# A change to a kernel

A Trainium2 kernel in raw Bass. Each change is traced through the code before it is run; then its result is given, and at the end why.

## The inputs

From the reference program:

~~~python
kernel_name = 'mk_gnn_ffn_d2_gnn_r32_cc86c4'
~~~

The reference program's inputs, by name, type and shape:

~~~text
x: float32 [256, 512]
src: int32 [4352]
dst: int32 [4352]
edge_attr_512: float32 [4352, 512]
L0_gnn_W: float32 [512, 512]
L0_gnn_b: float32 [512]
L0_gnn_diffusion_weights: float32 [4]
L0_ffn_Wr: float32 [512, 4]
L0_ffn_br: float32 [4]
L0_ffn_Wgate: float32 [4, 512, 4]
L0_ffn_bgate: float32 [4, 4]
L0_ffn_W1: float32 [16, 512, 64]
L0_ffn_W3: float32 [16, 512, 64]
L0_ffn_W2: float32 [16, 64, 512]
L1_gnn_path_coeffs: float32 [64]
L1_gnn_path_indices: int32 [64, 3]
L1_ffn_controller: float32 [512, 16, 4]
L1_ffn_f1: float32 [512, 16, 4, 32]
L1_ffn_f2: float32 [16, 4, 32, 512]
~~~

## The kernel

This version passes the check below. Parts that the changes do not touch are left out, as marked.

~~~python
import concourse.bass as bass
from concourse import mybir
from contextlib import ExitStack
def graph_and_experts(nc, x, src, dst, edge, gnn_w, gnn_b, diff_w, wr, br, wgate, bgate,
                      w1, w3, w2, coef, paths, ctrl, f1, f2, out):
    F32, BF16, I32 = mybir.dt.float32, mybir.dt.bfloat16, mybir.dt.int32
    ALU, ACT, AX = mybir.AluOpType, mybir.ActivationFunctionType, mybir.AxisListType
    P = 128
    N, D = x.shape
    H = N // P
    KC = D // P
    E = src.shape[0]
    T = E // P
    NP = coef.shape[0]
    U = 32
    NS = D // U
    G = wr.shape[1]
    EX = wgate.shape[1]
    HC = w2.shape[0] // P
    STEPS = diff_w.shape[0] - 1
    TG = 16
    NG = N // TG
    ES = ctrl.shape[1]
    FC = f2.shape[0] // P
    EQ = ES // FC
    FE = P // EQ
    PH = P // TG
    BLOCKS = [10, 14, 10]
    FIRST = [0, 10, 24]
    KEPT = [5, 5, 4]
    PT = 4
    SB = (NS * U).bit_length() - 1
    PG = 16
    NB = len(BLOCKS)
    QT = -(-T // 4)
    BMAX = max(BLOCKS)
    LATE = FIRST[2]
    SLOTS = 7
    DR = 2
    assert sum(BLOCKS) == T and STEPS == 3
    with ExitStack() as ctx:
        def sb(name, shape, dt=F32):
            return ctx.enter_context(nc.sbuf_tensor(name, shape, dt))
        def sem(name):
            return ctx.enter_context(nc.semaphore(name))
        psum = ctx.enter_context(nc.psum_tensor("psum", [P, 8 * 512], F32))
        bank = [psum[:, i * 512:(i + 1) * 512] for i in range(8)]
        def path_sums(k):
            return psum[:, bass.ds(k * PT + 4 * 512, PT * U)]
# ... lines 50 to 56 left out
        xparts = sb("xparts", [P, 3, H, D], BF16)
        ident = sb("ident", [P, P])
        iota_b = sb("iota_b", [P, N], BF16)
        node_id = sb("node_id", [P, H])
# ... lines 61 to 70 left out
        def carve(base, dt_size=4):
            at = [0]
            flat = base
            def take(shape, dt=F32):
                n = 1
                for s in shape:
                    n *= s
                words = n if dt != BF16 else (n + 1) // 2
                v = flat[:, at[0]:at[0] + words]
                at[0] += words
                assert at[0] <= flat.shape[1], (at[0], flat.shape)
                if dt != F32:
                    v = v.bitcast(dt)
                names = "abcd"[:len(shape)]
                if len(shape) > 1:
                    v = v.rearrange(f"p ({' '.join(names)}) -> p {' '.join(names)}",
                                    **{c: s for c, s in zip(names, shape)})
                return v
            return take
        take = carve(big[:, :])
        w_sb = take([KC, D])
        w1_sb = take([KC, w1.shape[1]])
        w3_sb = take([KC, w3.shape[1]])
        w2_sb = take([HC, D])
        src_oh = take([T, N], BF16)
# ... lines 96 to 98 left out
        take = carve(big[:, :])
# ... lines 100 to 104 left out
        take = carve(late)
        xnT = take([KC, N])
        bias_b = take([D])
        eye = take([H, N])
        adj = take([H, N])
        cur = take([H, D])
        cmat = take([H, N])
        link_b = take([H, N], BF16)
        rsum = take([H, 1])
        rinv = take([H, 1])
        w0sum = take([H, 1])
        series, series2 = (xparts[:, k].rearrange("p h d -> p (h d)").bitcast(F32).rearrange("p (h n) -> p h n", h=H)
                           for k in range(2))
        src_bc = carve(small)([T * P], BF16)
        take = carve(late)
        take([KC, N])
        hT = take([HC, N])
        gate = [take([N]), take([N])]
        twT = take([N])
        spread = take([HC * P])
        src_b = take([T], BF16)
        ident_b = take([P], BF16)
        dw_b = take([STEPS + 1])
        route_bias = take([G + EX])
        tw_sb = take([H * EX])
        w_cat = take([KC, G + EX])
        take = carve(edges[:, 0:LATE, :].rearrange("p t f -> p (t f)"))
        f1_sb = take([KC, f1.shape[1]])
        f2_lo = take([6, D])
        ctrl_sb = take([KC, ES])
        f2_hi = carve(late)([FC - 6, D])
        take = carve(big[:, :])
        xnT2 = take([KC, N])
        logit = take([N])
        tie = take([N])
        top = take([NG])
        permT = take([N])
        permT_b = take([N], BF16)
        select = take([FC * P], BF16)
        group_of = take([PH])
        perm_bd = take([H, PH, ES])
        yT = take([KC, ES, NG])
        perm_f = take([FC, N])
        inner = take([FC, NG])
        z = take([FC, N])
        def load_words(engine, words, n):
            regs = [engine.alloc_register(f"{engine.engine.name}_word{i}") for i in range(n, n + PG)]
            engine.load(regs, path_w[0:1, n % NP:n % NP + PG])
            for i, r in enumerate(regs):
                words[n + i] = engine.snap(r, donate=True, min_val=0, max_val=2 ** (3 * SB) - 1)
        def column(words, n, k):
            v = words[n]
            if k:
                v = v // 2 ** (SB * k)
            if k < 2:
                v = v % 2 ** SB
            return nc.s_assert_within(v, 0, (NS - 1) * U,
                                      skip_runtime_bounds_check_because="segment numbers are below the segments")
        def scatter_order(b):
            tiles = [FIRST[b] + i % BLOCKS[b] for i in range(KEPT[b], KEPT[b] + BLOCKS[b])]
            return [(FIRST[b] + i, t) for i, t in enumerate(tiles)]
        def gather_bank(t):
            return bank[(0, 1, 2, 4, 5, 6, 7, 3)[t % 8]] if t < BLOCKS[0] else bank[0]
        def copied_before(t):
            return (min(t, BLOCKS[0]) + 1) // 2 + max(t - BLOCKS[0], 0)
        def sum_banks(b):
            return [4, 5, 6, 7] + [1] * (KEPT[b] - PT)
        def banks_before(b):
            return sum(len(sum_banks(i)) for i in range(b))
        def perm_bank(j):
            return bank[6 + j % 2] if j < 4 else bank[j - 4]
        def f2_sb(c):
            return f2_lo[:, c, :] if c < 6 else f2_hi[:, c - 6, :]
        x_in, idx_in, w_in, w1_in, w3_in, w2_in = (sem(n) for n in
                                                   ("x_in", "idx_in", "w_in", "w1_in", "w3_in", "w2_in"))
        edge_in = [sem(f"edge_in{b}") for b in range(NB)]
        ctrl_in, f1_in, f2_in, f2b_in, small_in, stored = (sem(n) for n in ("ctrl_in", "f1_in", "f2_in", "f2b_in", "small_in", "stored"))
        bias_in, path_in, packed = sem("bias_in"), sem("path_in"), sem("packed")
        made = sem("made")
        const = sem("const")
        chain = sem("chain")
        var_ready, root_ready = sem("var_ready"), sem("root_ready")
        xn_ready, xnT_ps, xnT_ready = sem("xn_ready"), sem("xnT_ps"), sem("xnT_ready")
        idx_ready, onehot = sem("idx_ready"), sem("onehot")
        h_ps, h_ready = sem("h_ps"), sem("h_ready")
        bc_ps, bc_copied, src_made = sem("bc_ps"), sem("bc_copied"), sem("src_made")
        cnt_ps, link_ready, sym_ps, adj_ready = (sem(n) for n in ("cnt_ps", "link_ready", "sym_ps", "adj_ready"))
        cmat_ready, s2_ps, s3_ps, series_ready, series2_ready = (
            sem(n) for n in ("cmat_ready", "s2_ps", "s3_ps", "series_ready", "series2_ready"))
        diff_ps, relu_done = sem("diff_ps"), sem("relu_done")
        logit_ps, route_in, exp_done, tw_ready, twT_ps, twT_ready = (
            sem(n) for n in ("logit_ps", "route_in", "exp_done", "tw_ready", "twT_ps", "twT_ready"))
        up_ps, gated, hid, tw_ps, hid_w, down_ps, x2_ready = (
            sem(n) for n in ("up_ps", "gated", "hid", "tw_ps", "hid_w", "down_ps", "x2_ready"))
        part_a, part_r, parts_ready = sem("part_a"), sem("part_r"), sem("parts_ready")
        gat_ps, gathered, gathered_odd = sem("gat_ps"), sem("gathered"), sem("gathered_odd")
        cleared, mults, sums, psums = sem("cleared"), sem("mults"), sem("sums"), sem("psums")
        block_ps, block_out = sem("block_ps"), sem("block_out")
        dst_made, scattered, x3_ready = sem("dst_made"), sem("scattered"), sem("x3_ready")
        half_done = sem("half_done")
        lg_ps, perm_ready, pt_ps, bd_ready, y_ps, y_even = (
            sem(n) for n in ("lg_ps", "perm_ready", "pt_ps", "bd_ready", "y_ps", "y_even"))
        y_odd = sem("y_odd")
        pf_ps, pf_ready, in_ps, in_low, in_high, z_ready, res_ps, fin = (
            sem(n) for n in ("pf_ps", "pf_ready", "in_ps", "in_low", "in_high", "z_ready", "res_ps", "fin"))
        sel_ready = sem("sel_ready")
        block = ctx.enter_context(nc.Block())
        def halves(ap):
            return ap.rearrange("(h p) f -> p h f", p=P)
        def rows(ap):
            return ap.rearrange("(c p) n -> p c n", p=P)
        edge_v = edge.rearrange("(p t) f -> p t f", p=P)
        @block.sync
        def _(sp):
            sp.dma_start(idx_i[:, 0], src.rearrange("(p t) -> p t", p=P)).then_inc(idx_in, 16)
            sp.dma_start(idx_i[:, 1], dst.rearrange("(p t) -> p t", p=P)).then_inc(idx_in, 16)
            sp.dma_start(xs[:], halves(x)).then_inc(x_in, 16)
            sp.dma_start(bias_b, gnn_b.rearrange("(o n) -> o n", o=1).broadcast_to([P, D])).then_inc(bias_in, 16)
            sp.dma_start(dw_b, diff_w.rearrange("(o n) -> o n", o=1).broadcast_to([P, STEPS + 1])).then_inc(bias_in, 16)
            sp.dma_start(w_sb, rows(gnn_w)).then_inc(w_in, 16)
            sp.dma_start(w1_sb, rows(w1)).then_inc(w1_in, 16)
            sp.dma_start(w3_sb, rows(w3)).then_inc(w3_in, 16)
            sp.dma_start(w2_sb, rows(w2)).then_inc(w2_in, 16)
            for b in range(NB - 1):
                t = FIRST[b]
                sp.dma_start(edges[:, t:t + BLOCKS[b], :], edge_v[:, t:t + BLOCKS[b], :]).then_inc(edge_in[b], 16)
            sp.wait_ge(x2_ready, H)
            sp.dma_start(edges[:, LATE:T, :], edge_v[:, LATE:T, :]).then_inc(edge_in[NB - 1], 16)
            sp.wait_ge(mults, NP * (NB - 1))
            sp.dma_start(ctrl_sb, rows(ctrl)).then_inc(ctrl_in, 16)
            sp.dma_start(f1_sb, rows(f1)).then_inc(f1_in, 16)
            sp.dma_start(f2_lo, rows(f2)[:, 0:6, :]).then_inc(f2_in, 16)
            sp.wait_ge(mults, NP * NB)
            sp.dma_start(f2_hi, rows(f2)[:, 6:FC, :]).then_inc(f2b_in, 16)
            for h in range(H):
                sp.wait_ge(fin, h + 1)
                sp.dma_start(halves(out)[:, h, :], xs[:, h, :]).then_inc(stored, 16)
            sp.wait_ge(stored, 16 * H)
        @block.gpsimd
        def _(pool):
            def eye_of(ap, base, made_at):
                pool.wait_ge(made, made_at)
                return nc.gpsimd.affine_select(out=ap, in_=ap, compare_op=ALU.not_equal, fill=1.0, base=base,
                                               pattern=[[-1, ap.shape[-1]]], channel_multiplier=1)
            nc.gpsimd.memset(ident[:], 0.0).then_inc(made, 1)
            nc.gpsimd.memset(ident_b, 0.0).then_inc(made, 1)
            nc.gpsimd.memset(eye, 0.0).then_inc(made, 1)
# ... lines 252 to 256 left out
            nc.gpsimd.memset(eps[:], 1e-5).then_inc(const, 1)
            eye_of(ident[:], 0, 1).then_inc(const, 1)
            eye_of(ident_b, 0, 2).then_inc(const, 1)
            for h in range(H):
# ... lines 261 to 267 left out
            def clear(b):
                if b == 0:
                    pool.wait_ge(x2_ready, H)
                if b >= 2:
                    pool.wait_ge(scattered, FIRST[b - 1])
                nc.gpsimd.memset(rest_sums[b], 0.0).then_inc(cleared, 1)
# ... lines 274 to 283 left out
            pool.wait_ge(x3_ready, H)
            nc.gpsimd.memset(select[0:ES, :], 0.0).then_inc(made, 1)
            nc.gpsimd.memset(group_of, 1.0).then_inc(made, 1)
            nc.gpsimd.iota(tie[0:ES, :].rearrange("p (g t) -> p g t", t=TG), pattern=[[0, NG], [1, TG]], base=0,
                           channel_multiplier=0, allow_small_or_imprecise_dtypes=True).then_inc(sel_ready, 1)
            pool.wait_ge(made, 6)
# ... lines 290 to 292 left out
            nc.gpsimd.affine_select(out=group_of, in_=group_of, compare_op=ALU.is_ge, fill=0.0, base=TG - 1,
                                    pattern=[[TG, PH]], channel_multiplier=-1).then_inc(sel_ready, 1)
            se_v = select[0:ES, :].rearrange("k (e j) -> k e j", e=ES)
            nc.gpsimd.affine_select(out=se_v, in_=se_v, compare_op=ALU.not_equal, fill=1.0, base=0,
                                    pattern=[[-1, ES], [0, FE]], channel_multiplier=1).then_inc(sel_ready, 1)
        @block.scalar
        def _(act):
            act.dma_start(route_bias[:, 0:G], br.rearrange("(o n) -> o n", o=1).broadcast_to([P, G])).then_inc(small_in, 16)
            act.dma_start(route_bias[:, G:], bgate.rearrange("(o n) -> o n", o=1).broadcast_to([P, EX])).then_inc(small_in, 16)
            act.dma_start(w_cat[:, :, 0:G], rows(wr)).then_inc(small_in, 16)
            act.dma_start(w_cat[:, :, G:], rows(wgate)).then_inc(small_in, 16)
            act.dma_start(coef_b[:], coef.rearrange("(o n) -> o n", o=1).broadcast_to([P, NP])).then_inc(small_in, 16)
            act.dma_start(path_i, paths.rearrange("(o n) k -> o n k", o=1)).then_inc(path_in, 16)
            def root_of_variance(n, h):
                act.wait_ge(var_ready, H * n + h + 1)
                nc.scalar.activation(root[:, h:h + 1], mv[:, h, 1:2], ACT.Sqrt, bias=eps[:]).then_inc(root_ready, 1)
            def copy_xnT(stage, to):
                act.wait_ge(xnT_ps, 2 * stage + 1)
                nc.scalar.activation(to[:, 0:2, :].rearrange("p c n -> p (c n)"), bank[0], ACT.Copy)\
                    .then_inc(xnT_ready, 1)
            act.wait_ge(const, 4)
            def copy_broadcast(lo, hi):
                for q in range(lo, hi):
                    n = min(4, T - 4 * q) * P
                    act.wait_ge(bc_ps, q + 1)
                    nc.scalar.activation(src_bc[:, q * 512:q * 512 + n], bank[6 + q % 2][:, 0:n], ACT.Copy)\
                        .then_inc(bc_copied, 1)
            nc.scalar.activation(root[:, H:H + 1], eps[:], ACT.Sqrt)
# ... lines 321 to 324 left out
            copy_xnT(0, xnT)
            act.wait_ge(xnT_ps, 2)
            nc.scalar.activation(xnT[:, 2:4, :].rearrange("p c n -> p (c n)"), bank[1], ACT.Copy).then_inc(xnT_ready, 1)
            act.wait_ge(xnT_ready, 2)
            for h in range(H):
                act.wait_ge(diff_ps, h + 1)
                nc.scalar.activation(xn[:, h, :], bank[6 + h], ACT.Relu, scale=rinv[:, h, :]).then_inc(relu_done, 1)
            for h in range(H):
                root_of_variance(1, h)
            copy_xnT(1, xnT)
            act.wait_ge(route_in, 1)
            nc.scalar.activation(small[:, 0:40], small[:, 0:40], ACT.Exp).then_inc(exp_done, 1)
            for c in range(HC):
                act.wait_ge(up_ps, c + 1)
                if c >= 2:
                    act.wait_ge(hid, c - 1)
                nc.scalar.activation(gate[c % 2], bank[2 + c % 4][:, 0:N], ACT.Silu).then_inc(gated, 1)
            nc.scalar.activation(root[:, H:H + 1], eps[:], ACT.Sqrt)
            for h in range(H):
                root_of_variance(2, h)
                act.wait_ge(xn_ready, 2 * H + h + 1)
                nc.scalar.activation(xparts[:, 0, h, :], xn[:, h, :], ACT.Copy).then_inc(part_a, 1)
                act.wait_ge(part_r, 2 * h + 1)
                nc.scalar.activation(xparts[:, 1, h, :], xn[:, h, :], ACT.Copy).then_inc(part_a, 1)
            def copy_gathered(b):
                for t in range(FIRST[b], FIRST[b] + BLOCKS[b], 1 if b else 2):
                    act.wait_ge(gat_ps, t + 1)
                    if b >= 2 and t == FIRST[b]:
                        act.wait_ge(mults, NP * (b - 1))
                    nc.scalar.activation(x1g[b % 2][:, t - FIRST[b], :], gather_bank(t), ACT.Copy).then_inc(gathered, 1)
            copy_gathered(0)
            for b in range(NB):
                if b + 1 < NB:
                    copy_gathered(b + 1)
                if b >= 2:
                    act.wait_ge(scattered, FIRST[b - 1])
                for i, q in enumerate(sum_banks(b)):
                    act.wait_ge(block_ps, banks_before(b) + i + 1)
                    if i < PT:
                        nc.scalar.activation(
                            kept_sums[b][:, 0:PT, i * P:(i + 1) * P].rearrange("p t (k u) -> p k t u", u=U),
                            bank[q].rearrange("p (k t u) -> p k t u", t=PT, u=U), ACT.Copy).then_inc(block_out, 1)
                    else:
                        nc.scalar.activation(kept_sums[b][:, i, :], bank[q], ACT.Copy).then_inc(block_out, 1)
            for h in range(H):
                root_of_variance(3, h)
            copy_xnT(2, xnT2)
            def copy_perm(lo, hi):
                for j in range(lo, hi):
                    act.wait_ge(pf_ps, j + 1)
                    nc.scalar.activation(perm_f[:, 2 * j:2 * j + 2, :].rearrange("p c n -> p (c n)"), perm_bank(j),
                                         ACT.Copy).then_inc(pf_ready, 1)
            copy_perm(0, 2)
            for i in range(0, 2 * KC, 2):
                act.wait_ge(y_ps, i + 1)
                nc.scalar.activation(yT[:, i // 2, :, 0:PH].rearrange("p e g -> p g e"),
                                     bank[i % 4].rearrange("p (g e) -> p g e", e=ES), ACT.Copy).then_inc(y_even, 1)
            copy_perm(2, 4)
            for k in range(2):
                act.wait_ge(in_ps, k + 1)
                for q in range(2):
                    nc.scalar.activation(
                        inner[FE * q:FE * (q + 1), 8 * k:8 * k + 8, :],
                        bank[4 + k][FE * q:FE * (q + 1), :].rearrange("p (c e g) -> p c e g", e=EQ, g=NG)[:, :, q, :],
                        ACT.Relu).then_inc(in_low, 1)
                if k == 0:
                    copy_perm(4, FC // 2)
        @block.vector
        def _(dve):
            links = [0]
            lns = [0]
            def link(ins):
                links[0] += 1
                ins.then_inc(chain, 1)
                dve.wait_ge(chain, links[0])
            def variance(h):
                link(nc.vector.bn_stats(out=stats[:, h, :], in_=xs[:, h, :]))
                nc.vector.bn_aggr(out=mv[:, h, :], in_=stats[:, h, :]).then_inc(var_ready, 1)
            def normalise(h):
                lns[0] += 1
                dve.wait_ge(root_ready, lns[0])
                link(nc.vector.reciprocal(rstd[:, h:h + 1], root[:, h:h + 1]))
                nc.vector.tensor_scalar(xn[:, h, :], xs[:, h, :], mv[:, h, 0:1], rstd[:, h:h + 1],
                                        ALU.subtract, ALU.mult).then_inc(xn_ready, 1)
            def copy_xnT(stage, to):
                dve.wait_ge(xnT_ps, 2 * stage + 2)
                nc.vector.tensor_copy(to[:, 2:4, :].rearrange("p c n -> p (c n)"), bank[1]).then_inc(xnT_ready, 1)
            def one_hots(lo, hi):
                for t in range(lo, hi):
                    nc.vector.tensor_scalar(src_oh[:, t, :], iota_b[:], idx_f[:, 0, t:t + 1], None, ALU.is_equal)\
                        .then_inc(onehot, 1)
                    nc.vector.tensor_scalar(dst_ohb[:, t, :], iota_b[:], idx_f[:, 1, t:t + 1], None, ALU.is_equal)\
                        .then_inc(onehot, 1)
# ... lines 418 to 431 left out
            link(nc.vector.scalar_tensor_tensor(out=pw, in0=path_i[:, :, 2:3], scalar=float(NS * U), in1=path_i[:, :, 1:2],
                                                op0=ALU.mult, op1=ALU.add))
            link(nc.vector.scalar_tensor_tensor(out=pw, in0=pw, scalar=float(NS * U), in1=path_i[:, :, 0:1],
                                                op0=ALU.mult, op1=ALU.add))
            nc.vector.tensor_scalar(pw, pw, float(U), None, ALU.mult).then_inc(packed, 1)
            for h in range(H):
                dve.wait_ge(cnt_ps, 1)
                nc.vector.tensor_scalar(link_b[:, h, :], bank[4 + h][:, 0:N], 0.5, None, ALU.is_gt).then_inc(link_ready, 1)
            def src_one_hots(lo, hi):
                for q in range(lo, hi):
                    n = min(4, T - 4 * q) * P
                    dve.wait_ge(bc_copied, q + 1)
                    for h in range(H):
                        nc.vector.tensor_scalar(src_t[:, h, q * 512:q * 512 + n], src_bc[:, q * 512:q * 512 + n],
                                                node_id[:, h:h + 1], None, ALU.is_equal).then_inc(src_made, 1)
            dve.wait_ge(bias_in, 32)
            dve.wait_ge(sym_ps, 1)
            for h in range(H):
                last = nc.vector.scalar_tensor_tensor(out=adj[:, h, :], in0=bank[0][:, h * N:(h + 1) * N], scalar=0.5,
                                                      in1=eye[:, h, :], op0=ALU.is_gt, op1=ALU.add,
                                                      accum_out=rsum[:, h, :])
                last.then_inc(adj_ready, 1)
# ... lines 454 to 456 left out
            for h in range(H):
                nc.vector.tensor_scalar(cmat[:, h, :], adj[:, h, :], rinv[:, h, :], None, ALU.mult).then_inc(cmat_ready, 1)
            nc.vector.tensor_scalar(series2, adj, dw_b[:, 2:3], None, ALU.mult).then_inc(chain, 1)
            nc.vector.tensor_scalar(series, adj, dw_b[:, 1:2], None, ALU.mult).then_inc(chain, 1)
            nc.vector.tensor_scalar(w0sum, rsum, dw_b[:, 0:1], None, ALU.mult).then_inc(chain, 1)
            links[0] += 3
            dve.wait_ge(chain, links[0])
            for h in range(H):
                link(nc.vector.scalar_tensor_tensor(out=series[:, h, :], in0=eye[:, h, :], scalar=w0sum[:, h, :],
                                                    in1=series[:, h, :], op0=ALU.mult, op1=ALU.add))
            src_one_hots(0, 1)
            dve.wait_ge(h_ps, 1)
            nc.vector.tensor_tensor(cur[:, 0, :], bank[2], bias_b, ALU.add).then_inc(h_ready, 1)
            dve.wait_ge(s2_ps, 1)
            for h in range(H):
                nc.vector.scalar_tensor_tensor(out=series2[:, h, :], in0=bank[1][:, h * N:(h + 1) * N], scalar=dw_b[:, 3:4],
                                               in1=series2[:, h, :], op0=ALU.mult, op1=ALU.add).then_inc(series2_ready, 1)
            dve.wait_ge(h_ps, 2)
            nc.vector.tensor_tensor(cur[:, 1, :], bank[3], bias_b, ALU.add).then_inc(h_ready, 1)
            src_one_hots(1, 3)
            dve.wait_ge(s3_ps, 1)
            for h in range(H):
                nc.vector.tensor_tensor(series[:, h, :], series[:, h, :], bank[4][:, h * N:(h + 1) * N], ALU.add)\
                    .then_inc(series_ready, 1)
            src_one_hots(3, QT)
# ... lines 482 to 489 left out
            R = H * (1 + G)
            sm = [0]
            def room(n):
                v = small[:, sm[0]:sm[0] + n]
                sm[0] += n
                return v
# ... lines 496 to 508 left out
            def pairs():
                return room(R * G * G).rearrange("p (r i j) -> p r i j", i=G, j=G)
# ... lines 511 to 520 left out
            link(nc.vector.tensor_tensor(
                eq.rearrange("p r i j -> p r (i j)"), eq.rearrange("p r i j -> p r (i j)"),
                low.rearrange("p (o i) j -> p o (i j)", o=1).broadcast_to([P, R, G * G]), ALU.mult))
            link(nc.vector.tensor_tensor(gt, gt, eq, ALU.add))
            rank = room(R * G).rearrange("p (r k) -> p r k", k=G)
            link(nc.vector.tensor_reduce(rank.rearrange("p r (k o) -> p r k o", o=1), gt, AX.X, ALU.add))
            first, second = (room(R * G).rearrange("p (r k) -> p r k", k=G) for _ in range(2))
            s1, s2, keep = (room(R).rearrange("p (r o) -> p r o", o=1) for _ in range(3))
            link(nc.vector.scalar_tensor_tensor(out=first, in0=rank, scalar=0.0, in1=p2, op0=ALU.is_equal, op1=ALU.mult))
            link(nc.vector.scalar_tensor_tensor(out=second, in0=rank, scalar=1.0, in1=p2, op0=ALU.is_equal, op1=ALU.mult))
            link(nc.vector.tensor_reduce(s1, first, AX.X, ALU.add))
            link(nc.vector.tensor_reduce(s2, second, AX.X, ALU.add))
            link(nc.vector.tensor_tensor(keep, s1, s2, ALU.add))
            link(nc.vector.tensor_scalar(keep, keep, 0.9, None, ALU.is_le))
            link(nc.vector.tensor_tensor(s2, s2, keep, ALU.mult))
            link(nc.vector.tensor_tensor(second, second, keep.broadcast_to([P, R, G]), ALU.mult))
            link(nc.vector.tensor_tensor(first, first, second, ALU.add))
            link(nc.vector.scalar_tensor_tensor(out=s1, in0=s1, scalar=1e-9, in1=s2, op0=ALU.add, op1=ALU.add))
            link(nc.vector.reciprocal(s1, s1))
            link(nc.vector.tensor_tensor(first, first, s1.broadcast_to([P, R, G]), ALU.mult))
            tw = tw_sb.rearrange("p (h g k) -> p h g k", h=H, g=G)
            fh = first.rearrange("p (h r) k -> p h r k", h=H)
            for h in range(H):
                nc.vector.scalar_tensor_tensor(
                    out=tw[:, h], in0=fh[:, h, 0, :].rearrange("p (k o) -> p k o", o=1).broadcast_to([P, G, G]),
                    scalar=float(G) ** -0.5, in1=fh[:, h, 1:, :], op0=ALU.mult, op1=ALU.mult).then_inc(tw_ready, 1)
            def hidden(c):
                dve.wait_ge(gated, c + 1)
                nc.vector.tensor_tensor(hT[:, c, :], gate[c % 2], bank[2 + c % 4][:, N:2 * N], ALU.mult).then_inc(hid, 1)
            for c in range(HC):
                if c == 2:
# ... lines 552 to 554 left out
                for j in {5: (0,), 6: (1,), 7: (2, 3)}.get(c, ()):
                    dve.wait_ge(tw_ps, j + 1)
                    dve.wait_ge(hid, 2 * j + 2)
                    v = hT[:, 2 * j:2 * j + 2, :].rearrange("p c n -> p (c n)")
                    nc.vector.tensor_tensor(v, v, bank[(0, 1, 6, 7)[j]], ALU.mult).then_inc(hid_w, 1)
            for h in range(H):
                dve.wait_ge(down_ps, h + 1)
                nc.vector.tensor_tensor(xs[:, h, :], xs[:, h, :], bank[2 + h], ALU.add).then_inc(x2_ready, 1)
                dve.wait_ge(x2_ready, h + 1)
                variance(h)
# ... lines 565 to 578 left out
            for b in range(NB):
# ... lines 580 to 584 left out
                def multiply(p):
                    i1, i2 = column(words, p0 + p, 0), column(words, p0 + p, 1)
                    if p0 + p >= SLOTS:
                        dve.wait_ge(psums, p0 + p + 1 - SLOTS)
                    nc.vector.scalar_tensor_tensor(
                        out=prod[:, (p0 + p) % SLOTS, 0:tiles], in0=xg[:, 0:tiles, bass.ds(i1, U)], scalar=coef_b[:, p:p + 1],
                        in1=edges[:, FIRST[b]:FIRST[b] + tiles, bass.ds(i2, U)],
                        op0=ALU.mult, op1=ALU.mult).then_inc(mults, 1)
                def add(p):
                    to = column(words, p0 + p, 2)
                    if p == 0:
                        dve.wait_ge(mults, p0 + p + 1)
                    if p0 + p:
                        dve.wait_ge(sums, p0 + p)
                    v = es[:, :, bass.ds(to, U)]
                    nc.vector.tensor_tensor(v, v, prod[:, (p0 + p) % SLOTS, KEPT[b]:tiles], ALU.add).then_inc(sums, 1)
                multiply(0)
                for p in range(NP):
                    if p + 1 < NP:
                        multiply(p + 1)
                    if p % PG == 4 and (b, p) < (NB - 1, NP - PG):
                        load_words(dve, words, p0 + (p // PG + 1) * PG)
                    add(p)
            for h in range(H):
                dve.wait_ge(half_done, h + 1)
                nc.vector.tensor_tensor(xs[:, h, :], xs[:, h, :], bank[2 + h], ALU.add).then_inc(x3_ready, 1)
                if h:
                    normalise(h - 1)
                dve.wait_ge(x3_ready, h + 1)
                variance(h)
            normalise(H - 1)
            copy_xnT(2, xnT2)
            dve.wait_ge(sel_ready, 4)
            dve.wait_ge(lg_ps, 1)
            link(nc.vector.scalar_tensor_tensor(out=logit[0:ES, :], in0=tie[0:ES, :], scalar=1e-6 / (TG - 1),
                                                in1=bank[4][0:ES, 0:N], op0=ALU.mult, op1=ALU.add))
            lg = logit[0:ES, :].rearrange("p (g t) -> p g t", t=TG)
            tp = top[0:ES, :].rearrange("p (g o) -> p g o", o=1)
            link(nc.vector.tensor_reduce(tp, lg, AX.X, ALU.max))
            link(nc.vector.tensor_tensor(permT[0:ES, :].rearrange("p (g t) -> p g t", t=TG), lg,
                                         tp.broadcast_to([ES, NG, TG]), ALU.is_equal))
            nc.vector.tensor_copy(permT_b[0:ES, :], permT[0:ES, :]).then_inc(perm_ready, 1)
            for h in range(H):
                dve.wait_ge(pt_ps, H)
                nc.vector.tensor_tensor(
                    perm_bd[:, h], bank[5][:, h * ES:(h + 1) * ES].rearrange("p (o e) -> p o e", o=1).broadcast_to([P, PH, ES]),
                    group_of.rearrange("p (g o) -> p g o", o=1).broadcast_to([P, PH, ES]), ALU.mult).then_inc(bd_ready, 1)
            for i in range(1, 2 * KC, 2):
                dve.wait_ge(y_ps, i + 1)
                nc.vector.tensor_copy(yT[:, i // 2, :, PH:].rearrange("p e g -> p g e"),
                                      bank[i % 4].rearrange("p (g e) -> p g e", e=ES)).then_inc(y_odd, 1)
            for k in range(2):
                dve.wait_ge(in_ps, k + 1)
                for q in range(2, EQ):
                    nc.vector.tensor_scalar(
                        inner[FE * q:FE * (q + 1), 8 * k:8 * k + 8, :],
                        bank[4 + k][FE * q:FE * (q + 1), :].rearrange("p (c e g) -> p c e g", e=EQ, g=NG)[:, :, q, :],
                        0.0, None, ALU.max).then_inc(in_high, 1)
                dve.wait_ge(in_low, 2 * (k + 1))
                dve.wait_ge(in_high, 2 * (k + 1))
                for j in range(k * FC // 4, (k + 1) * FC // 4):
                    dve.wait_ge(pf_ready, j + 1)
                    nc.vector.tensor_tensor(
                        z[:, 2 * j:2 * j + 2, :].rearrange("p c (g t) -> p (c g) t", t=TG),
                        perm_f[:, 2 * j:2 * j + 2, :].rearrange("p c (g t) -> p (c g) t", t=TG),
                        inner[:, 2 * j:2 * j + 2, :].rearrange("p c (g o) -> p (c g) o", o=1).broadcast_to([P, 2 * NG, TG]),
                        ALU.mult).then_inc(z_ready, 1)
            for h in range(H):
                dve.wait_ge(res_ps, h + 1)
                nc.vector.tensor_tensor(xs[:, h, :], xs[:, h, :], bank[6 + h], ALU.add).then_inc(fin, 1)
        @block.tensor
        def _(pe):
            mm = nc.tensor.matmul
            def keep_warm(to, n):
                for _ in range(n):
                    mm(to[:, 0:N], zero_b[:], iota_b[:], start=True, stop=True)
            def transpose_xn(stage):
                for h in range(H):
                    if stage:
                        keep_warm(bank[5], ((34, 6), (18, 12))[stage - 1][h])
                    pe.wait_ge(xn_ready, H * (stage if stage < 2 else 3) + h + 1)
                    for kc in range(KC):
                        last = nc.tensor.transpose(bank[kc // 2][:, (kc % 2) * N + h * P:(kc % 2) * N + (h + 1) * P],
                                                   xn[:, h, kc * P:(kc + 1) * P], ident[:])
                        if h == H - 1 and kc % 2 == 1:
                            last.then_inc(xnT_ps, 1)
                if stage:
                    keep_warm(bank[5], 8)
                pe.wait_ge(xnT_ready, 2 * (stage + 1))
            pe.wait_ge(const, 4 + 2 + H)
            pe.wait_ge(idx_ready, 2)
            def broadcast(q):
                if q >= 2:
                    pe.wait_ge(bc_copied, q - 1)
                for t in range(4 * q, min(4 * q + 4, T)):
                    last = mm(bank[6 + q % 2][:, (t % 4) * P:(t % 4 + 1) * P], src_b[:, t:t + 1].broadcast_to([P, P]),
                              ident_b, start=True, stop=True)
                last.then_inc(bc_ps, 1)
            def count(lo, hi):
                for t in range(lo, hi):
                    pe.wait_ge(onehot, 2 * (t + 1))
                    for h in range(H):
                        last = mm(bank[4 + h][:, 0:N], src_oh[:, t, h * P:(h + 1) * P], dst_ohb[:, t, :],
                                  start=t == 0, stop=t == T - 1)
                if hi == T:
                    last.then_inc(cnt_ps, 1)
# ... lines 691 to 698 left out
            def project(h):
                for kc in range(KC):
                    last = mm(bank[2 + h], xnT[:, kc, h * P:(h + 1) * P], w_sb[:, kc, :], start=kc == 0, stop=kc == KC - 1)
                last.then_inc(h_ps, 1)
            def square(to, left, right, done, ready):
                for h in range(H):
                    for c in range(H):
                        if ready is not None:
                            pe.wait_ge(ready, c + 1)
                        last = mm(to[:, h * N:(h + 1) * N], left[:, c, h * P:(h + 1) * P], right[:, c, :],
                                  start=c == 0, stop=c == H - 1)
                last.then_inc(done, 1)
# ... lines 711 to 714 left out
            for h in range(H):
                for c in range(H):
                    o = bank[0][:, h * N + c * P:h * N + (c + 1) * P]
                    mm(o, ident_b, link_b[:, h, c * P:(c + 1) * P], start=True, stop=False)
                    last = mm(o, link_b[:, c, h * P:(h + 1) * P], ident_b, start=False, stop=True)
            last.then_inc(sym_ps, 1)
            project(1)
# ... lines 722 to 739 left out
            for c in range(HC):
                if c >= 4:
                    pe.wait_ge(hid, c - 3)
                for n, w in enumerate((w1_sb, w3_sb)):
                    for kc in range(KC):
                        last = mm(bank[2 + c % 4][:, n * N:(n + 1) * N], w[:, kc, c * P:(c + 1) * P], xnT[:, kc, :],
                                  start=kc == 0, stop=kc == KC - 1)
                last.then_inc(up_ps, 1)
                if c == 4:
                    pe.wait_ge(tw_ready, H)
                    for h in range(H):
                        last = nc.tensor.transpose(bank[7][0:EX, h * P:(h + 1) * P], tw_sb[:, h * EX:(h + 1) * EX], ident[:])
                    last.then_inc(twT_ps, 1)
                for j in {5: (0,), 6: (1, 2), 7: (3,)}.get(c, ()):
                    pe.wait_ge(twT_ready, 1)
                    pe.wait_ge(sel_ready, 1)
                    for i in (2 * j, 2 * j + 1):
                        last = mm(bank[(0, 1, 6, 7)[j]][:, (i % 2) * N:(i % 2 + 1) * N], spread[0:EX, i * P:(i + 1) * P],
                                  twT[0:EX, :], start=True, stop=True)
                    last.then_inc(tw_ps, 1)
            pe.wait_ge(w2_in, 16)
            for h in range(H):
                for c in range(HC):
                    if h == 0 and c % 2 == 0:
                        pe.wait_ge(hid_w, c // 2 + 1)
                    last = mm(bank[2 + h], hT[:, c, h * P:(h + 1) * P], w2_sb[:, c, :], start=c == 0, stop=c == HC - 1)
                last.then_inc(down_ps, 1)
            def gather_part(t, h, k):
                last = mm(gather_bank(t), src_t[:, h, t * P:(t + 1) * P], xparts[:, k, h, :],
                          start=h == 0 and k == 0, stop=h == H - 1 and k == 2)
                if h == H - 1 and k == 2:
                    last.then_inc(gat_ps, 1)
            def gather(t):
                if t >= BLOCKS[0] or t % 2 == 0:
                    pe.wait_ge(gathered, copied_before(t) if t >= BLOCKS[0] else copied_before(t - 7))
                else:
                    pe.wait_ge(gathered_odd, (t - 7) // 2)
                for h in range(H):
                    for k in range(3):
                        gather_part(t, h, k)
            def scatter(b, n, t):
                i = t - FIRST[b]
                if i == 0:
                    pe.wait_ge(block_out, banks_before(b + 1))
                pe.wait_ge(dst_made, n + 1)
                sums_of = kept_sums[b][:, i, :] if i < KEPT[b] else rest_sums[b][:, i - KEPT[b], :]
                for h in range(H):
                    last = mm(bank[2 + h], dst_oh[:, n % DR, h * P:(h + 1) * P], sums_of, start=n == 0, stop=n == T - 1)
                    if n == T - 1:
                        last.then_inc(half_done, 1)
                if n < T - 1:
                    last.then_inc(scattered, 1)
# ... lines 792 to 809 left out
            for b in range(NB):
                gathers = list(range(FIRST[b + 1], FIRST[b + 1] + BLOCKS[b + 1])) if b + 1 < NB else []
                scatters = scatter_order(b - 1) if b else []
                scatter_at = [1 + i * (NP - 4) // len(scatters) for i in range(len(scatters))]
                gather_at = [3 + i * (NP - 4) // len(gathers) for i in range(len(gathers))]
                if b:
                    pe.wait_ge(block_out, banks_before(b))
                    pe.wait_ge(sums, NP * b)
                else:
                    pe.wait_ge(gathered, copied_before(BLOCKS[0]))
                    pe.wait_ge(gathered_odd, BLOCKS[0] // 2)
                for q in sum_banks(b):
                    mm(bank[q], zero_b[:], src_t[:, 0, 0:512], start=True, stop=False)
                for p in range(NP):
                    to = column(words, NP * b + p, 2)
                    pe.wait_ge(mults, NP * b + p + 1)
                    slot = (NP * b + p) % SLOTS
                    last = mm(path_sums(to), ident[:], prod[:, slot, 0:PT].rearrange("p t u -> p (t u)"),
                              start=False, stop=False, skip_group_check=True)
                    if KEPT[b] > PT:
                        last = mm(psum[:, bass.ds(to + 512, U)], ident[:], prod[:, slot, PT, :],
                                  start=False, stop=False, skip_group_check=True)
                    last.then_inc(psums, 1)
                    if p in scatter_at:
                        scatter(b - 1, *scatters[scatter_at.index(p)])
                    if p in gather_at:
                        gather(gathers[gather_at.index(p)])
                    if p % PG == 7 and (b, p) < (NB - 1, NP - PG):
                        load_words(pe, words, NP * b + (p // PG + 1) * PG)
                for q in sum_banks(b):
                    mm(bank[q], zero_b[:], src_t[:, 0, 0:512], start=False, stop=True).then_inc(block_ps, 1)
            pe.wait_ge(sums, NP * NB)
            for n, t in scatter_order(NB - 1):
                scatter(NB - 1, n, t)
            transpose_xn(2)
            pe.wait_ge(ctrl_in, 16)
            for kc in range(KC):
                last = mm(bank[4][0:ES, 0:N], ctrl_sb[:, kc, :], xnT2[:, kc, :], start=kc == 0, stop=kc == KC - 1)
            last.then_inc(lg_ps, 1)
            keep_warm(bank[7], 18)
            pe.wait_ge(perm_ready, 1)
            for h in range(H):
                nc.tensor.transpose(bank[5][:, h * ES:(h + 1) * ES], permT[0:ES, h * P:(h + 1) * P], ident[0:ES, 0:ES])\
                    .then_inc(pt_ps, 1)
            def spread_perm(lo, hi):
                for j in range(lo, hi):
                    if j in (2, 3):
                        pe.wait_ge(pf_ready, j - 1)
                    for c in (2 * j, 2 * j + 1):
                        last = mm(perm_bank(j)[:, (c % 2) * N:(c % 2 + 1) * N], select[0:ES, c * P:(c + 1) * P],
                                  permT_b[0:ES, :], start=True, stop=True)
                    last.then_inc(pf_ps, 1)
            spread_perm(0, 2)
            keep_warm(bank[3], 4)
            pe.wait_ge(bd_ready, H)
            for i in range(2 * KC):
                if i >= 4:
                    pe.wait_ge((y_even, y_odd)[i % 2], (i - 4) // 2 + 1)
                mm(bank[i % 4], xn[:, i % 2, (i // 2) * P:(i // 2 + 1) * P], perm_bd[:, i % 2].rearrange("p g e -> p (g e)"),
                   start=True, stop=True).then_inc(y_ps, 1)
            spread_perm(2, 4)
            pe.wait_ge(y_even, KC)
            pe.wait_ge(y_odd, KC)
            pe.wait_ge(f1_in, 16)
            for c in range(FC):
                for kc in range(KC):
                    last = mm(bank[4 + c // 8][:, (c % 8) * EQ * NG:(c % 8 + 1) * EQ * NG], f1_sb[:, kc, c * P:(c + 1) * P],
                              yT[:, kc, c * EQ:(c + 1) * EQ, :].rearrange("p e g -> p (e g)"), start=kc == 0, stop=kc == KC - 1)
                if c % 8 == 7:
                    last.then_inc(in_ps, 1)
                if c == 7:
                    spread_perm(4, FC // 2)
# ... lines 882 to 884 left out
            for h in range(H):
                for c in range(FC):
                    if h == 0 and c % 2 == 0:
                        pe.wait_ge(z_ready, c // 2 + 1)
                    last = mm(bank[6 + h], z[:, c, h * P:(h + 1) * P], f2_sb(c), start=c == 0, stop=c == FC - 1)
                last.then_inc(res_ps, 1)
def kernel(**inputs):
# ... lines 892 to 895 left out
    E, D, HID = a["L0_ffn_W1"].shape
# ... lines 897 to 907 left out
    args = [nc.dram_tensor(f"in_{k}", v.shape, mybir.dt.from_np(v.dtype), kind="ExternalInput").ap()
            for k, v in arrays.items()]
    out = nc.dram_tensor("out", a["x"].shape, mybir.dt.float32, kind="ExternalOutput").ap()
# ... lines 911 to 914 left out
~~~

## The check

Each version is built for the chip and then run in the instruction-level simulator with its race detector on. The run must end, and the outputs must be finite and agree with the reference within bounds. A version can fail by a data race, a semaphore race, a deadlock, NaN or inf, wrong values, a read of memory that it has not written, or a refusal by the build. The simulator fills memory that was never written with NaN and refuses most reads of bytes that still belong to an earlier tile.

## Change 1, to the kernel above

~~~diff
--- before.py
+++ after.py
@@ -135,6 +135,7 @@
         f2_hi = carve(late)([FC - 6, D])
         take = carve(big[:, :])
         xnT2 = take([KC, N])
+        logit_t = take([H, ES])
         logit = take([N])
         tie = take([N])
         top = take([NG])
@@ -205,6 +206,7 @@
         lg_ps, perm_ready, pt_ps, bd_ready, y_ps, y_even = (
             sem(n) for n in ("lg_ps", "perm_ready", "pt_ps", "bd_ready", "y_ps", "y_even"))
         y_odd = sem("y_odd")
+        lg_copied, lgT_ps = sem("lg_copied"), sem("lgT_ps")
         pf_ps, pf_ready, in_ps, in_low, in_high, z_ready, res_ps, fin = (
             sem(n) for n in ("pf_ps", "pf_ready", "in_ps", "in_low", "in_high", "z_ready", "res_ps", "fin"))
         sel_ready = sem("sel_ready")
@@ -374,6 +376,9 @@
                     act.wait_ge(pf_ps, j + 1)
                     nc.scalar.activation(perm_f[:, 2 * j:2 * j + 2, :].rearrange("p c n -> p (c n)"), perm_bank(j),
                                          ACT.Copy).then_inc(pf_ready, 1)
+            for h in range(H):
+                act.wait_ge(lg_ps, h + 1)
+                nc.scalar.activation(logit_t[:, h, :], bank[4 + h][:, 0:ES], ACT.Copy).then_inc(lg_copied, 1)
             copy_perm(0, 2)
             for i in range(0, 2 * KC, 2):
                 act.wait_ge(y_ps, i + 1)
@@ -615,9 +620,9 @@
             normalise(H - 1)
             copy_xnT(2, xnT2)
             dve.wait_ge(sel_ready, 4)
-            dve.wait_ge(lg_ps, 1)
+            dve.wait_ge(lgT_ps, 1)
             link(nc.vector.scalar_tensor_tensor(out=logit[0:ES, :], in0=tie[0:ES, :], scalar=1e-6 / (TG - 1),
-                                                in1=bank[4][0:ES, 0:N], op0=ALU.mult, op1=ALU.add))
+                                                in1=bank[6][0:ES, 0:N], op0=ALU.mult, op1=ALU.add))
             lg = logit[0:ES, :].rearrange("p (g t) -> p g t", t=TG)
             tp = top[0:ES, :].rearrange("p (g o) -> p g o", o=1)
             link(nc.vector.tensor_reduce(tp, lg, AX.X, ALU.max))
@@ -843,9 +848,15 @@
                 scatter(NB - 1, n, t)
             transpose_xn(2)
             pe.wait_ge(ctrl_in, 16)
-            for kc in range(KC):
-                last = mm(bank[4][0:ES, 0:N], ctrl_sb[:, kc, :], xnT2[:, kc, :], start=kc == 0, stop=kc == KC - 1)
-            last.then_inc(lg_ps, 1)
+            for h in range(H):
+                for kc in range(KC):
+                    last = mm(bank[4 + h][:, 0:ES], xnT2[:, kc, h * P:(h + 1) * P], ctrl_sb[:, kc, :],
+                              start=kc == 0, stop=kc == KC - 1)
+                last.then_inc(lg_ps, 1)
+            for h in range(H):
+                pe.wait_ge(lg_copied, h + 1)
+                last = nc.tensor.transpose(bank[6][0:ES, h * P:(h + 1) * P], logit_t[:, h, :], ident[:])
+            last.then_inc(lgT_ps, 1)
             keep_warm(bank[7], 18)
             pe.wait_ge(perm_ready, 1)
             for h in range(H):
~~~

### Trace

1. The diff, hunk by hunk.
 - `logit_t = take([H, ES])` enters the carve of `big` after `xnT2`, moving `logit`, `tie` and everything through `z`.
 - Semaphores `lg_copied` and `lgT_ps` are added.
 - ScalarE gains H copies, `bank[4 + h][:, 0:ES]` into `logit_t`, between `copy_xnT(2, xnT2)` and `copy_perm(0, 2)`.
 - VectorE waits on `lgT_ps` instead of `lg_ps`, and reads `bank[6]` instead of `bank[4]`.
 - TensorE computes the logits token-major in banks 4 and 5, waits on `lg_copied`, and transposes into bank 6.

2. Sizes. `bank[2 + h]` takes a D-wide output and fills a bank, so D = 512 and KC = 4. `bank[i % 4].rearrange("p (g e) -> p g e", e=ES)` with PH = 8 gives ES = 64. The `in_high` waits of 2 per k over `range(2, EQ)` give EQ = 4, hence FC = 16. `xnT[:, 0:2, :]` fills one bank, so N = 256 and H = 2. The indices j = 0..3 at c = 5, 6, 7 cover HC = 8.

3. Does the carve still fit? In words the last carve of `big` is xnT2 1024, logit_t 128, logit 256, tie 256, top 16, permT 256, permT_b 128, select 1024, group_of 8, perm_bd 1024, yT 4096, perm_f 4096, inner 256, z 4096: 16664. The first carve needs at least w_sb 2048 + w1_sb 4096 + w3_sb 4096 + w2_sb 4096 + src_oh 34·256/2 = 4352: 18688, and its assertion already holds. So `big` has at least 18688 words, and neither the assertion nor the SBUF total is affected.

4. Do the shifted buffers land on live bytes? The block-stage carve of `big` is left out, so individual overlaps cannot be named. What matters is whether any block-stage tile is still in use. GpSimd writes `select`, `group_of` and `tie` after `pool.wait_ge(x3_ready, H)`. VectorE raises that after `half_done`, which comes from the last scatter matmuls (n = T-1 = 33). Those follow every gather, every path-sum matmul and `pe.wait_ge(sums, NP * NB)`. ScalarE's last `block_out` copies are awaited by the scatter with i == 0. Every block-stage reader and writer on view therefore precedes `x3_ready` = 2, whichever words each tile covers, and a shift of 128 words changes nothing.

5. Who writes words 1024..1151, now `logit_t`, and when? ScalarE writes after `act.wait_ge(lg_ps, h + 1)`. That increment follows `pe.wait_ge(xnT_ready, 6)`, which includes VectorE's `copy_xnT(2)`, itself after `x3_ready`. `xnT2` ends at word 1024, so the tensors are adjacent and disjoint. `logit` begins at 1152, so VectorE's write of it does not touch `logit_t`.

6. Logit matmuls. h = 0: `xnT2[:, kc, 0:128]` is [128, 128] stationary and `ctrl_sb[:, kc, :]` is [128, 64] moving, giving [128, 64] in `bank[4][:, 0:64]`. kc = 0 starts and kc = 3 stops. h = 1 does the same in `bank[5]` with nodes 128..255. The values are logits[node, e], the transpose of the previous [e, node]. Each group has its own bank, so one start flag cannot clear the other's written bits.

7. Were banks 4 and 5 free? Bank 5 held `keep_warm(bank[5], 8)` output in columns 0..255, written by TensorE itself and read by nobody; the Trainium skill states that matmuls start and complete in program order. Bank 4 last held path sums, copied out by ScalarE before `block_out` reached `banks_before(3)`, which the final scatters await. Both are free.

8. Can ScalarE's copy collide with TensorE? The Trainium skill says two engines on one bank and quadrant at once raise a collision. At `lg_ps` = 1 ScalarE reads bank 4 while TensorE writes bank 5. At `lg_ps` = 2 ScalarE reads bank 5. TensorE meanwhile passes `lg_copied` ≥ 1 and writes bank 6. The next write to bank 5 is the `permT` transpose, behind `pe.wait_ge(lg_copied, 2)` and `perm_ready`. The next write to bank 4 is the f1 matmuls, later still. The banks stay apart at every moment.

9. Transpose. `logit_t[:, h, :]` is [128, 64] fp32 and `ident[:]` [128, 128] fp32, so the output is [64, 128], matching `bank[6][0:ES, h*128:(h+1)*128]`. h = 0 fills columns 0..127 and h = 1 fills 128..255. `lg_copied` reaches 1, then 2, incremented only by ScalarE, so each wait names one particular copy. `lgT_ps` rises once, on the second transpose, which completes after the first. VectorE's `bank[6][0:ES, 0:N]` is exactly the written region. A later flag clearing written bits in bank 6 leaves data intact, as neither transpose accumulates.

10. Does bank 6 have another user near this? Before: block-stage sums for segments, copied out under `block_out`. After: `spread_perm(0, 2)` with `perm_bank(0) = bank[6]`, behind `pe.wait_ge(perm_ready, 1)`. VectorE raises `perm_ready` in the copy to `permT_b`, after the `link` on the instruction reading bank 6. In between, `keep_warm(bank[7], 18)` writes only bank 7, so VectorE's read of bank 6 has the bank alone.

11. Could the new waits form a cycle? ScalarE: `copy_xnT(2)`, then `lg_ps` 1 and 2, then `pf_ps` 1. TensorE: `xnT_ready` 6, `ctrl_in`, `lg_ps` twice, `lg_copied` 1 and 2, `lgT_ps`, `perm_ready`, then `pf_ps`. VectorE: `xnT_ready`, `sel_ready` 4, `lgT_ps` 1, then `perm_ready`. ScalarE needs nothing from VectorE between its xnT copy and the logit copies but VectorE's own xnT copy, through `xnT_ready` 6. If the new loop stood after `copy_perm(0, 2)` it would hang, but it stands before it. The queues advance.

12. Leftover waits on `lg_ps`: the only printed former wait was VectorE's, now replaced. The final value is 2 and ScalarE waits for 1 then 2. Lines 882 to 884 are left out and are not guessed at.

13. Operand rules and values. ScalarE reads fp32 PSUM and writes fp32 SBUF; VectorE has one PSUM input beside `tie` in SBUF. Contraction order over kc is unchanged, and the copy and identity transpose preserve fp32 values apart from possible rounding. `permT` picks the maximum per group of 16; a last-bit difference could change it only at a near tie, for which nothing printed gives evidence. That stays a small residual risk.

14. Weighing: no fault was found. The riskiest new access is VectorE's read of `bank[6]`, between the transposes and `spread_perm(0, 2)`. It is closed by `dve.wait_ge(lgT_ps, 1)` before it and `pe.wait_ge(perm_ready, 1)` after it. The forecast is a pass.

Verdict before the run: it passes the check (chance of passing: 91 in 100).

### Result

The version passed the check.

## Why change 1 passed

A near version failed with a data race:

~~~text
PsumBankConflict: PSUM bank conflict (core 0): Activation READ(psum) and the earlier PE WRITE(psum) both use PSUM bank 4, partitions 0-31, and nothing orders them: the earlier instruction is PE instruction #982 and engine Activation is only synchronized with PE instructions through #978.
Prior Instruction I-10230 :  PE Matmult out=[dt.float32@psum_set+2112:[[4096, 128], [1, 64]]] in=[dt.float32@edges_set+11456:[[17408, 128], [1, 64]], dt.float32@big_set+896:[[23360, 128], [1, 128]]] start_tensor_calc=False stop_tensor_calc=True tile_size=(128, 128) tile_position=(0, 0)  update:S[lg_ps]++1
[cut]
~~~

From that version to this one:

~~~diff
--- before.py
+++ after.py
@@ -379,5 +379,5 @@
             for h in range(H):
                 act.wait_ge(lg_ps, h + 1)
-                nc.scalar.activation(logit_t[:, h, :], bank[4][:, h * ES:(h + 1) * ES], ACT.Copy).then_inc(lg_copied, 1)
+                nc.scalar.activation(logit_t[:, h, :], bank[4 + h][:, 0:ES], ACT.Copy).then_inc(lg_copied, 1)
             copy_perm(0, 2)
             for i in range(0, 2 * KC, 2):
@@ -851,5 +851,5 @@
             for h in range(H):
                 for kc in range(KC):
-                    last = mm(bank[4][:, h * ES:(h + 1) * ES], xnT2[:, kc, h * P:(h + 1) * P], ctrl_sb[:, kc, :],
+                    last = mm(bank[4 + h][:, 0:ES], xnT2[:, kc, h * P:(h + 1) * P], ctrl_sb[:, kc, :],
                               start=kc == 0, stop=kc == KC - 1)
                 last.then_inc(lg_ps, 1)
~~~

The easiest break is the overlap between ScalarE's copy of one half's logits and TensorE's matmuls for the other. `act.wait_ge(lg_ps, h + 1)` lets the first copy start at `lg_ps` = 1, while TensorE goes straight on to h = 1. This version writes `bank[4 + h][:, 0:ES]` and reads the same slice, so that overlap is bank 4 against bank 5.

The near version put both halves in `bank[4][:, h * ES:(h + 1) * ES]`. Its message names PE #982 writing `psum_set+2112`: 2112 = 4·512 + 64, the second half. The operand `big_set+896` is `xnT2` at kc = 3, h = 1 (3·256 + 128). Activation was synchronized only through #978, four matmuls earlier, which fits the first half's last one. The columns were disjoint but the bank was shared.

The rule comes from the message (same bank and partitions, nothing ordering them) and from the Trainium skill's PSUM page: guard by bank × quadrant, not by address.

Afterwards `pe.wait_ge(lg_copied, h + 1)` keeps bank 5 from reuse until its copy is done. `dve.wait_ge(lgT_ps, 1)` and `pe.wait_ge(perm_ready, 1)` bracket VectorE's read of bank 6. Chip behaviour is not run.

The trace in hindsight. The forecast was right. Step 8 decided it: at `lg_ps` = 1 ScalarE reads bank 4 while TensorE writes bank 5, exactly the separation the near version lacked. Step 14 ranked the `bank[6]` read as riskiest; that read is indeed closed by its two waits. The last carve's total recounts to 16664 words and the five tensors that step 3 lists from the first carve to 18688, and the message's row of 23360 words for `big` confirms the room. Step 4 rested partly on the left-out block-stage carve, but its ordering argument does not need the addresses. Step 13 left a doubt about near ties in `permT`; the pass settles it for the check's inputs only.

To carry over. When a matmul result is split into parts that another engine copies as each part finishes, check that the part being copied and the part being written lie in different PSUM banks (or quadrants), since disjoint columns of one bank still collide.
